# A change to a kernel

A Trainium2 kernel in Tile for eight cores. Each change is traced through the code before it is run; then its result is given, and at the end why.

## The inputs

From the reference program:

~~~python
kernel_name = 'mk_vit_tower_d1_tok_img4096_r4_6351e1'
~~~

The reference program's inputs, by name, type and shape, before any split over the cores:

~~~text
x: bfloat16 [32, 128, 64, 2]
L0_tok_log_dt: bfloat16 [128]
L0_tok_B: bfloat16 [128, 64, 2]
L0_tok_inv_A_real: bfloat16 [128, 64]
L0_tok_A_imag: bfloat16 [128, 64]
L0_attn_weight: bfloat16 [1024, 1024]
L0_attn_bias: bfloat16 [1024]
L0_ffn_W: bfloat16 [1024, 1024]
L0_ffn_b: bfloat16 [1024]
L0_ffn_A: bfloat16 [4, 8, 1024]
L0_ffn_Bm: bfloat16 [4, 1024, 8]
L0_ffn_Wr: bfloat16 [4, 1024]
~~~

## The kernel

This version passes the check below.

~~~python
import math
import numpy as np
from concourse import bass, mybir
from concourse.kernels.custom_comms.operand import get_peer_info
from concourse.libnrt import PhysicalAddress, logical_to_physical_core_id
F32 = mybir.dt.float32
BF = mybir.dt.bfloat16
ACT = mybir.ActivationFunctionType
ALU = mybir.AluOpType
MAGIC = 12582912.0
TWO_PI = 2.0 * math.pi * (1.0 - 5e-7)
EPS = 1e-5
PIECES = (((0, 4), (4, 8)),) * 2 + (((0, 2), (2, 4), (4, 6), (6, 8)),) * 2
STORES = (((0, 8),), ((0, 4), (4, 8)), ((0, 4), (4, 6), (6, 8)), ((0, 2), (2, 4), (4, 6), (6, 8)))
NT = 4
def input_shard_spec():
    c = ("core_a", "core_b", "hbm")
    return {
        "x": (None, c, None, None),
        "L0_tok_log_dt": (c,),
        "L0_tok_B": (c, None, None),
        "L0_tok_inv_A_real": (c, None),
        "L0_tok_A_imag": (c, None),
        "L0_attn_weight": (c, None),
        "L0_ffn_W": (c, None),
        "L0_ffn_b": (c,),
        "L0_ffn_Bm": (None, c, None),
    }
NA, NB = 16, 24
NL = NA + NB
GROUPS = ((0, 4), (4, 4), (8, 8))
def _constants():
    import ml_dtypes
    sgn = np.zeros((128, 5), np.float32)
    sgn[:, 0] = np.where(np.arange(128) % 2 == 0, 1.0, -1.0)
    sgn[:, 1:5] = [-2.0, 2.0, 2.0, -2.0]
    b = np.zeros((128, 256), np.float32)
    b[:, 0:128] = np.eye(128)
    for m in range(64):
        b[2 * m + 1, 128 + 2 * m] = 1.0
        b[2 * m, 128 + 2 * m + 1] = -1.0
    return sgn, b.astype(ml_dtypes.bfloat16)
def kernel(tc, ins, outs):
    nc = tc.nc
    out = outs[0]
    ks_, kb_ = _constants()
    table_s = nc.inline_tensor(ks_, name="s4d_signs")
    table_b = nc.inline_tensor(kb_, name="s4d_consts_bf16")
    from contextlib import ExitStack
    ENG = mybir.EngineType
    X = mybir.AxisListType.X
    with ExitStack() as es:
        pool = es.enter_context(tc.sbuf_pool(name="sb", bufs=1))
        work = es.enter_context(tc.sbuf_pool(name="work", bufs=2))
        ps_mm = es.enter_context(tc.psum_pool(name="ps_mm", bufs=3))
        ps_tr = es.enter_context(tc.psum_pool(name="ps_tr", bufs=2))
        ps_st = es.enter_context(tc.psum_pool(name="ps_st", bufs=2))
        ps_mi = es.enter_context(tc.psum_pool(name="ps_mi", bufs=1))
        es.enter_context(tc.manual_schedule(engines={ENG.PE, ENG.Activation, ENG.DVE, ENG.Pool, ENG.SP}))
        w1n = pool.tile([128, 1024], BF, name="w1n")
        w2n = pool.tile([128, 1024], BF, name="w2n")
        w1t = pool.tile([128, 4, 256], BF, name="w1t")
        w2t = [pool.tile([128, 512], BF, name="w2t0"), pool.tile([128, 640], BF, name="w2t1")]
        W1 = [pool.tile([128, 8, 256], BF, name=f"W1_{i}") for i in range(4)]
        W2 = [pool.tile([128, 8, 512], BF, name="W2_0"), pool.tile([128, 8, 640], BF, name="W2_1")]
        gat = [pool.tile([128, 8, 1024], BF, name=f"gat{t}") for t in range(NT)]
        kon = pool.tile([128, 16, NL], F32, name="kon")
        id16 = pool.tile([16, 16], F32, name="id16")
        sgn = pool.tile([128, 5], F32, name="sgn")
        nat0 = pool.tile([128, 128], F32, name="nat0")
        lags = pool.tile([128, NA + NB], F32, name="lags")
        kob = pool.tile([128, 256], BF, name="kob")
        ldt = pool.tile([16, 1], BF, name="ldt")
        iar = pool.tile([16, 64], BF, name="iar")
        aim = pool.tile([16, 64], BF, name="aim")
        bin_ = pool.tile([16, 128], BF, name="bin_")
        xin = pool.tile([32, 16, 128], BF, name="xin")
        acat = pool.tile([36, 1024], BF, name="acat")
        bmn = pool.tile([128, 33], BF, name="bmn")
        b1 = pool.tile([128, 1024], BF, name="b1")
        nc.sync.dma_start(out=ldt[:], in_=ins["L0_tok_log_dt"][:].unsqueeze(1))
        nc.sync.dma_start(out=iar[:], in_=ins["L0_tok_inv_A_real"][:, :])
        nc.sync.dma_start(out=aim[:], in_=ins["L0_tok_A_imag"][:, :])
        nc.sync.dma_start(out=w1n[:], in_=ins["L0_attn_weight"][:, :])
        nc.sync.dma_start(out=bin_[:], in_=ins["L0_tok_B"][:, :, :].rearrange("h n i -> h (n i)"))
        nc.sync.dma_start(out=kob[:], in_=table_b[:, :])
        nc.sync.dma_start(out=xin[:], in_=ins["x"][:, :, :, :].rearrange("c h n i -> c h (n i)"))
        nc.sync.dma_start(out=sgn[:], in_=table_s[:, :])
        nc.sync.dma_start(out=w2n[:], in_=ins["L0_ffn_W"][:, :])
        nc.sync.dma_start(out=b1[:], in_=ins["L0_attn_bias"][:].partition_broadcast(128))
        nc.sync.dma_start(out=acat[0:32, :], in_=ins["L0_ffn_A"][:, :, :].rearrange("e r i -> (e r) i"))
        nc.sync.dma_start(out=acat[32:36, :], in_=ins["L0_ffn_Wr"][:, :])
        nc.sync.dma_start(out=bmn[:, 0:32].rearrange("p (e r) -> p e r", e=4), in_=ins["L0_ffn_Bm"][:, :, :].rearrange("e o r -> o e r"))
        ones = pool.tile([128, 128], BF, name="ones")
        nc.vector.memset(ones[:], 1.0)
        nc.vector.memset(id16[:], 1.0)
        nc.vector.memset(nat0[:], 0.0)
        nc.vector.memset(nat0[32:33, :].rearrange("p (n i) -> p n i", i=2)[:, :, 1], -0.25)
        nc.vector.memset(kon[:], 0.0)
        nc.vector.memset(kon[32:33, :, NA:NA + 16], 1.0)
        nc.vector.memset(w2t[1][:, 512:640], 0.0)
        nc.sync.dma_start(out=w2t[1][33:34, 512:640], in_=ins["L0_ffn_b"][:].unsqueeze(0))
        nc.gpsimd.affine_select(out=id16[:], in_=id16[:], pattern=[[-1, 16]], base=0, channel_multiplier=1, compare_op=ALU.is_equal, fill=0.0)
        ok = dict(base=0, channel_multiplier=0, allow_small_or_imprecise_dtypes=True)
        nc.gpsimd.iota(lags[:, 0:8], pattern=[[128, 8]], **ok)
        nc.gpsimd.iota(lags[:, 8:16], pattern=[[128, 8]], **{**ok, "base": 1})
        nc.gpsimd.iota(lags[:, 16:32], pattern=[[1, 16]], **ok)
        nc.gpsimd.iota(lags[:, 32:40], pattern=[[16, 8]], **ok)
        nc.gpsimd.affine_select(out=kon[0:16], in_=lags[0:16].unsqueeze(1).to_broadcast([16, 16, NL]), pattern=[[-1, 16], [0, NL]], base=0,
                                channel_multiplier=1, compare_op=ALU.is_equal, fill=0.0)
        idb = kob[:, 0:128]
        swp = kob[:, 128:256]
        NP = sum(len(p) for p in PIECES)
        cc = es.enter_context(
            tc.collective(
                replica_groups=[list(range(8))],
                shared_outs=[w[:] for w in W1 + W2 + gat],
                sems=6 + NP,
            )
        )
        def transposes(c):
            p = ps_tr.tile([128, 1024], BF, name="p_tr", tag="tr")
            for ib in range(8):
                nc.tensor.transpose(p[:, 128 * ib:128 * ib + 128], c[:, 128 * ib:128 * ib + 128], idb)
            return p
        def share(all_, mine, sem):
            inc = cc.remote_dma_broadcast_einops(all_[:], mine, remote_sem=sem, repeat="R p f -> S p R f")
            cc.wait_inc(sem, inc, acquire=[all_[:]])
        p_d = ps_tr.tile([128, 512], F32, name="p_d", tag="tr")
        def warm(n, cols=512, p_d=p_d):
            for i in range(n):
                nc.tensor.matmul(p_d[:, 0:cols].rearrange("p (a b) -> p a b", b=128), lhsT=ones[:], rhs=ones[:].unsqueeze(1).to_broadcast([128, cols // 128, 128]), start=True, stop=True)
        dt = pool.tile([16, 1], F32, name="dt")
        sq = pool.tile([16, 2, 64], F32, name="sq")
        nat1 = pool.tile([16, 128], F32, name="nat1")
        half_pi = pool.tile([128, 1], F32, name="half_pi")
        epst = pool.tile([128, 1], F32, name="epst")
        zs = [pool.tile([128, 128], BF, name=f"z{i}") for i in range(2)]
        for z_ in zs:
            nc.vector.memset(z_[:], 0.0)
        nc.vector.memset(half_pi[:], math.pi / 2)
        nc.vector.memset(epst[:], EPS)
        def dup(ap):
            return ap.unsqueeze(2).to_broadcast([16, 64, 2])
        def prs(ap):
            return ap.rearrange("h (n i) -> h n i", i=2)
        natd = pool.tile([16, 128], F32, name="natd")
        ldtf = pool.tile([16, 1], F32, name="ldtf")
        nc.scalar.activation(dt[:], ldt[:], ACT.Exp)
        nc.vector.tensor_copy(ldtf[:], ldt[:])
        nc.scalar.activation(prs(natd[:]), dup(iar[:]), ACT.Exp, bias=ldtf[:, 0:1])
        nc.scalar.activation(prs(nat1[:]), dup(iar[:]), ACT.Exp)
        nc.vector.tensor_scalar(out=prs(nat0[0:16]), in0=dup(aim[:]), scalar1=dt[:, 0:1], scalar2=1.0 / (2.0 * math.pi), op0=ALU.mult, op1=ALU.mult)
        nc.scalar.activation(sq[:, 0], aim[:], ACT.Square)
        nc.scalar.activation(sq[:, 1], prs(nat1[:])[:, :, 0], ACT.Square)
        p_ar = ps_mi.tile([128, 4, 16], F32, name="p_ar", tag="mi")
        el = [pool.tile([128, n, NL], F32, name=f"el{g}") for g, (_, n) in enumerate(GROUPS)]
        cs = [pool.tile([128, 2, n, NL], F32, name=f"cs{g}") for g, (_, n) in enumerate(GROUPS)]
        ff_ = [pool.tile([128, 2, n * NL], F32, name=f"fr{g}") for g, (_, n) in enumerate(GROUPS)]
        fk = [pool.tile([128, n * NL], F32, name=f"fk{g}") for g, (_, n) in enumerate(GROUPS)]
        p_ang = {}
        def angles(g):
            lo, n = GROUPS[g]
            p_ang[g] = ps_mm.tile([128, n * NL], F32, name=f"p_t{g}", tag="mm")
            nc.tensor.matmul(p_ang[g][:], lhsT=nat0[:], rhs=kon[:, lo:lo + n].rearrange("p h l -> p (h l)"), start=True, stop=True)
        def decay_exponent(g):
            lo, n = GROUPS[g]
            nc.vector.tensor_tensor(out=el[g][:], in0=lags[:].unsqueeze(1).to_broadcast([128, n, NL]),
                                    in1=p_ar[:, 3, lo:lo + n].unsqueeze(2).to_broadcast([128, n, NL]), op=ALU.mult)
        def decay(g):
            nc.scalar.activation(el[g][:], el[g][:], ACT.Exp, scale=-1.0)
        def fraction(g, step=None):
            if step != 1:
                nc.vector.tensor_scalar(out=fk[g][:], in0=p_ang[g][:], scalar1=MAGIC, scalar2=None, op0=ALU.add)
            if step != 0:
                nc.vector.scalar_tensor_tensor(out=ff_[g][:, 1], in0=fk[g][:], scalar=MAGIC, in1=p_ang[g][:], op0=ALU.subtract, op1=ALU.subtract)
        def sin_cos(g):
            f = [ff_[g][:, q].rearrange("p (h l) -> p h l", l=NL) for q in (0, 1)]
            nc.scalar.activation(cs[g][:, 1], f[1], ACT.Sin, scale=-TWO_PI)
            nc.scalar.activation(cs[g][:, 0], f[0], ACT.Sin, scale=-TWO_PI, bias=half_pi[:, 0:1])
        nc.tensor.transpose(p_ar[:, 3], natd[:], id16[:])
        angles(0)
        angles(1)
        decay_exponent(0)
        decay_exponent(1)
        decay(0)
        decay(1)
        p1 = pool.tile([16, 128], F32, name="p1")
        p2 = pool.tile([16, 128], F32, name="p2")
        ff = pool.tile([16, 2, 128], F32, name="ff")
        m2 = pool.tile([16, 128], F32, name="m2")
        nc.gpsimd.tensor_tensor(out=prs(m2[:]), in0=dup(sq[:, 0]), in1=dup(sq[:, 1]), op=ALU.add)
        nc.gpsimd.tensor_tensor(out=p1[:], in0=bin_[:], in1=nat1[:], op=ALU.mult)
        nc.gpsimd.tensor_tensor(out=p2[:], in0=bin_[:], in1=dup(aim[:]), op=ALU.mult)
        nc.gpsimd.tensor_tensor(out=prs(ff[:, 0]), in0=dup(prs(p2[:])[:, :, 1]), in1=dup(prs(p1[:])[:, :, 0]), op=ALU.subtract)
        nc.gpsimd.tensor_tensor(out=prs(ff[:, 1]), in0=dup(prs(p1[:])[:, :, 1]), in1=dup(prs(p2[:])[:, :, 0]), op=ALU.add)
        nc.tensor.transpose(p_ar[:, 2], m2[:], id16[:])
        c1 = pool.tile([128, 1024], BF, name="w1_c")
        nsum = pool.tile([128, 1], F32, name="w1_nsum")
        junk = pool.tile([128, 512], BF, name="junk")
        rm = pool.tile([128, 16], F32, name="rm")
        rm4 = pool.tile([128, 4, 16], F32, name="rm4")
        f4 = pool.tile([128, 4, 16], F32, name="f4")
        nc.vector.tensor_tensor_reduce(out=junk[:], in0=w1n[:, 0:512], in1=w1n[:, 512:1024], scale=-1.0, scalar=0.0, op0=ALU.add, op1=ALU.add, accum_out=nsum[:])
        fraction(0)
        nc.vector.tensor_scalar(out=c1[:, 0:512], in0=w1n[:, 0:512], scalar1=1024.0, scalar2=nsum[:, 0:1], op0=ALU.mult, op1=ALU.add)
        nc.vector.scalar_tensor_tensor(out=ff_[0][:, 0], in0=ff_[0][:, 1], scalar=-1.0, in1=ff_[0][:, 1], op0=ALU.mult, op1=ALU.max)
        nc.vector.reciprocal(rm[:], p_ar[:, 2])
        nc.vector.tensor_scalar(out=c1[:, 512:1024], in0=w1n[:, 512:1024], scalar1=1024.0, scalar2=nsum[:, 0:1], op0=ALU.mult, op1=ALU.add)
        nc.vector.tensor_tensor(out=rm4[:], in0=rm[:].unsqueeze(1).to_broadcast([128, 4, 16]), in1=sgn[:, 1:5].unsqueeze(2).to_broadcast([128, 4, 16]), op=ALU.mult)
        sin_cos(0)
        p_x = ps_tr.tile([128, 512], BF, name="p_x", tag="tr")
        for h in range(16):
            nc.tensor.transpose(p_x[:, 32 * h:32 * h + 32], xin[:, h, :], kob[0:32, 0:32])
        warm(1)
        x1 = pool.tile([128, 512], BF, name="x1")
        nc.scalar.activation(x1[:], p_x[:], ACT.Copy, scale=sgn[:, 0:1])
        p_q = ps_mm.tile([128, 2, 16], F32, name="p_q", tag="mm")
        for q in range(2):
            nc.tensor.transpose(p_q[:, q], ff[:, q], id16[:])
        rib = [pool.tile([128, 2, n, NB], F32, name=f"rib{g}") for g, (_, n) in enumerate(GROUPS)]
        uu = [pool.tile([128, 2, n, 8], F32, name=f"uu{g}") for g, (_, n) in enumerate(GROUPS)]
        ras = {}
        def make_ra(g, eng=nc.vector):
            n = GROUPS[g][1]
            ras[g] = pool.tile([128, 2, n, NA], F32, name=f"ra{g}")
            eng.tensor_tensor(out=ras[g][:], in0=cs[g][:, :, :, 0:NA], in1=el[g][:, :, 0:NA].unsqueeze(1).to_broadcast([128, 2, n, NA]), op=ALU.mult)
        make_ra(0)
        nc.vector.tensor_tensor(out=f4[:].rearrange("p (a b) h -> p a b h", a=2), in0=p_q[:].unsqueeze(1).to_broadcast([128, 2, 2, 16]),
                                in1=rm4[:].rearrange("p (a b) h -> p a b h", a=2), op=ALU.mult)
        p_w = [ps_st.tile([128, 512], BF, name="p_w", tag="st") for _ in range(2)]
        for i in range(2):
            for ib in range(4):
                nc.tensor.transpose(p_w[i][:, 128 * ib:128 * ib + 128], c1[:, 512 * i + 128 * ib:512 * i + 128 * ib + 128], idb)
        warm(1, 256)
        p_x2 = ps_mm.tile([128, 512], F32, name="p_x2", tag="mm")
        x2 = pool.tile([128, 512], BF, name="x2")
        nc.tensor.matmul(p_x2[:], lhsT=swp, rhs=x1[:], start=True, stop=True)
        for i in range(2):
            nc.scalar.mul(w1t[:, 2 * i:2 * i + 2].rearrange("p a b -> p (a b)"), p_w[i][:], 1.0 / 1024.0)
            if i == 0:
                nc.scalar.copy(x2[:], p_x2[:])
        def make_u(g, between=(lambda: None,) * 3, eng=nc.vector):
            lo, n = GROUPS[g]
            sh = [128, 2, n, 8]
            ra = ras[g]
            dr = pool.tile(sh, F32, name=f"dr_{g}")
            u1 = pool.tile(sh, F32, name=f"u1_{g}")
            u2 = pool.tile(sh, F32, name=f"u2_{g}")
            fs = f4[:, :, lo:lo + n]
            eng.tensor_tensor(out=dr[:], in0=ra[:, :, :, 8:16], in1=ra[:, :, :, 0:8], op=ALU.subtract)
            between[0]()
            eng.tensor_tensor(out=u1[:], in0=dr[:, 0].unsqueeze(1).to_broadcast(sh), in1=fs[:, 2:4].unsqueeze(3).to_broadcast(sh), op=ALU.mult)
            eng.tensor_tensor(out=u2[:], in0=dr[:, 1].unsqueeze(1).to_broadcast(sh), in1=fs[:, 1:3].unsqueeze(3).to_broadcast(sh), op=ALU.mult)
            between[1]()
            eng.tensor_tensor(out=uu[g][:], in0=u1[:], in1=u2[:], op=ALU.add)
            between[2]()
        def make_rib(g):
            for q in (1, 0):
                nc.gpsimd.tensor_tensor(out=rib[g][:, q], in0=cs[g][:, q, :, NA:], in1=el[g][:, :, NA:], op=ALU.mult)
        V0, G1, G2 = {}, {}, {}
        def gen(t, engs, step=4, defer=False, between=(), first=None, last=None, gfirst=False):
            i, lo = ((0, 0), (1, 0), (2, 0), (2, 4))[t]
            v0 = work.tile([128, 4, 128], BF, name="v0")
            g1 = work.tile([128, 4, 8, 32], BF, name="g1")
            g2 = work.tile([128, 4, 8, 32], BF, name="g2")
            va = work.tile([128, 4, 8, 16], BF, name="va")
            vb = work.tile([128, 4, 8, 16], BF, name="vb")
            V0[t], G1[t], G2[t] = v0, g1, g2
            ev = {"v": nc.vector, "p": nc.gpsimd}
            vsh = [128, step, 8, 16]
            def v_(eng, v, q, k):
                hs = slice(lo + k, lo + k + step)
                eng.tensor_tensor(out=v[:, k:k + step], in0=rib[i][:, q, hs, 16:24].unsqueeze(3).to_broadcast(vsh),
                                  in1=rib[i][:, q, hs, 0:16].unsqueeze(2).to_broadcast(vsh), op=ALU.mult)
            def g_(eng, g, xx, q, k, n=step):
                gsh = [128, n, 8, 32]
                xv = xx[:, 128 * t + 32 * k:128 * t + 32 * (k + n)].rearrange("p (h c) -> p h c", h=n)
                eng.tensor_tensor(out=g[:, k:k + n], in0=xv.unsqueeze(2).to_broadcast(gsh),
                                  in1=uu[i][:, q, lo + k:lo + k + n, :].unsqueeze(3).to_broadcast(gsh), op=ALU.mult)
            for k in range(0, 4, step):
                w = engs[k // step]
                if not defer or gfirst:
                    g_(ev[w[0]], g1, x1, 0, k)
                    if first and k == 0:
                        first()
                    if gfirst:
                        g_(ev[w[3]], g2, x2, 1, k)
                v_(ev[w[1]], vb, 1, k)
                if last and k + step == 4:
                    last()
                v_(ev[w[2]], va, 0, k)
                if defer and not gfirst:
                    g_(ev[w[0]], g1, x1, 0, k)
                for i_ in between[k // step:k // step + 1]:
                    i_()
                if not gfirst:
                    for kk in range(k, k + step, 2):
                        g_(ev[w[3]], g2, x2, 1, kk, 2)
                def sub(k=k, w=w):
                    ev[w[4]].tensor_tensor(out=v0[:, k:k + step].rearrange("p h l -> p (h l)"), in0=va[:, k:k + step].rearrange("p h a b -> p (h a b)"),
                                           in1=vb[:, k:k + step].rearrange("p h a b -> p (h a b)"), op=ALU.subtract)
                if not defer:
                    sub()
            def finish(step, hs=slice(0, 4)):
                if step == 0:
                    sub()
                    return
                a, b = (g[:, hs].rearrange("p h a b -> p (h a b)") for g in (g1, g2))
                nc.vector.tensor_tensor(out=a, in0=a, in1=b, op=ALU.add)
                G2[t] = None
            return finish
        def share_w1(lo):
            for i in (lo, lo + 1):
                share(W1[i], w1t[:, i], cc.sems[i])
        make_rib(0)
        make_u(0, (lambda: None, lambda: fraction(1, 0), lambda: fraction(1, 1)))
        p_w2 = transposes(w2n)
        p_e = ps_st.tile([128, 512], F32, name="p_e", tag="st")
        warm(1, p_d=p_e)
        angles(2)
        p_a = ps_tr.tile([128, 8, 36], BF, name="p_a", tag="tr")
        at0 = pool.tile([128, 8, 36], BF, name="at0")
        at = pool.tile([128, 8, 36], BF, name="at")
        asum = pool.tile([128, 36], F32, name="asum")
        for ib in range(8):
            nc.tensor.transpose(p_a[:, ib, :], acat[:, 128 * ib:128 * ib + 128], kob[0:36, 0:36])
        gen(0, ("vppvv", "vpppv"), 2, between=(lambda: share_w1(0),))
        share_w1(2)
        def share_w2(i):
            share(W2[i], w2t[i][:], cc.sems[4 + i])
        S = [dict() for _ in range(NT)]
        def rstd_of(stats, name, want_std=None, want_mean=None):
            mv = work.tile([128, 2], F32, name=name + "mv")
            nc.vector.bn_aggr(mv[:], stats[:])
            lv = work.tile([128, 1], F32, name=name + "lv")
            nc.scalar.activation(lv[:], mv[:, 1:2], ACT.Ln, bias=epst[:, 0:1])
            r = work.tile([128, 1], F32, name=name + "r")
            nc.scalar.activation(r[:], lv[:], ACT.Exp, scale=-0.5)
            if want_std is not None:
                nc.scalar.activation(want_std, lv[:], ACT.Exp, scale=0.5)
                nc.scalar.copy(want_mean, mv[:, 0:1])
            return r
        def st(t, fill=None, split=False):
            ht = work.tile([128, 8, 128], BF, name="ht")
            for pr in range(2):
                p_k = ps_st.tile([128, 2, 8, 32], F32, name="p_k", tag="st")
                for j in range(2):
                    hh = 2 * pr + j
                    nc.tensor.matmul(p_k[:, j], lhsT=V0[t][:, hh, :], rhs=G1[t][:, hh], start=True, stop=G2[t] is None)
                    if G2[t] is not None:
                        nc.tensor.matmul(p_k[:, j], lhsT=V0[t][:, hh, :], rhs=G2[t][:, hh], start=False, stop=True)
                hv = ht[:, :, 64 * pr:64 * pr + 64].rearrange("p l (h c) -> p h l c", h=2)
                if split and pr == 1:
                    for l in (slice(0, 2), slice(2, 8)):
                        nc.scalar.copy(hv[:, :, l], p_k[:, :, l])
                else:
                    nc.scalar.copy(hv, p_k[:])
                if fill and pr == 0:
                    fill()
            S[t]["ht"] = ht
        def tr_pe(t):
            ht = S[t]["ht"]
            p_h = ps_tr.tile([128, 1024], BF, name="p_h", tag="tr")
            for ib in range(8):
                nc.tensor.transpose(p_h[:, 128 * ib:128 * ib + 128], ht[:, ib, :], idb)
            S[t]["ph"] = p_h
            S[t]["st1"] = work.tile([128, 2, 6], F32, name="st1")
        def tr_stats(t, i, rstd=True):
            if i < 2:
                nc.vector.bn_stats(S[t]["st1"][:, i, :], S[t]["ph"][:, 512 * i:512 * i + 512])
            if i > 0 and rstd:
                S[t]["r1"] = rstd_of(S[t]["st1"], "a")
        def tr_hb(t, hf):
            if hf == 0:
                S[t]["hb"] = work.tile([128, 1024], F32, name="hb")
            o = slice(512 * hf, 512 * hf + 512)
            nc.vector.tensor_tensor(out=S[t]["hb"][:, o], in0=S[t]["ph"][:, o], in1=b1[:, o], op=ALU.add)
        def attn(t, hf, ibs=range(8)):
            s = S[t]
            if ibs[0] == 0:
                if hf == 0:
                    s["h2"] = work.tile([128, 1024], BF, name="h2")
                s["pm", hf] = ps_mm.tile([128, 512], F32, name="p_m", tag="mm")
            p_m = s["pm", hf]
            for ib in ibs:
                nc.tensor.matmul(
                    p_m[:].rearrange("p (r o) -> p r o", r=4), lhsT=s["ht"][:, ib, :],
                    rhs=W1[ib // 2][:, 4 * hf:4 * hf + 4, 128 * (ib % 2):128 * (ib % 2) + 128],
                    start=(ib == 0), stop=(ib == 7))
        def attn_out(t, hf):
            s = S[t]
            o = slice(512 * hf, 512 * hf + 512)
            nc.vector.scalar_tensor_tensor(out=s["h2"][:, o], in0=s["pm", hf][:], scalar=s["r1"][:, 0:1], in1=s["hb"][:, o], op0=ALU.mult, op1=ALU.add)
        def attn_stats(t, hf, fill=None):
            s = S[t]
            if hf == 0:
                s["st2"] = work.tile([128, 2, 6], F32, name="st2")
            nc.vector.bn_stats(s["st2"][:, hf, :], s["h2"][:, 512 * hf:512 * hf + 512])
            if fill:
                fill()
            if hf == 1:
                s["z"] = zs[t % 2]
                s["r2"] = rstd_of(s["st2"], "b", want_std=s["z"][:, 33:34], want_mean=s["z"][:, 32:33])
        def h2_t(t, copy=nc.vector.tensor_copy, parts=((0, 1),)):
            s = S[t]
            if "h2t" not in s:
                s["h2t"] = work.tile([128, 8, 128], BF, name="h2t")
            for part in parts:
                part = (part,) if isinstance(part, int) else part
                if copy is None:
                    for k, (pool_, tag, c) in enumerate(((ps_tr, "tr", nc.scalar.copy), (ps_st, "st", nc.vector.tensor_copy))):
                        p_t = pool_.tile([128, 256], BF, name="p_t", tag=tag)
                        for ib in (4 * part[0] + 2 * k, 4 * part[0] + 2 * k + 1):
                            nc.tensor.transpose(p_t[:, 128 * (ib % 2):128 * (ib % 2) + 128], s["h2"][:, 128 * ib:128 * ib + 128], idb)
                        c(s["h2t"][:, ib - 1:ib + 1].rearrange("p i t -> p (i t)"), p_t[:])
                    continue
                p_t = ps_tr.tile([128, 512 * len(part)], BF, name="p_t", tag="tr")
                for k, i in enumerate(part):
                    for ib in range(4):
                        o = 512 * k + 128 * ib
                        nc.tensor.transpose(p_t[:, o:o + 128], s["h2"][:, 512 * i + 128 * ib:512 * i + 128 * ib + 128], idb)
                for k, i in enumerate(part):
                    copy(s["h2t"][:, 4 * i:4 * i + 4].rearrange("p i t -> p (i t)"), p_t[:, 512 * k:512 * k + 512])
        def route(t):
            s = S[t]
            p_g = ps_mi.tile([128, 36], F32, name="p_g", tag="mi")
            for ib in range(8):
                nc.tensor.matmul(p_g[:], lhsT=s["h2t"][:, ib, :], rhs=at[:, ib, :], start=(ib == 0), stop=(ib == 7))
            mx = work.tile([128, 1], F32, name="mx")
            nc.vector.reduce_max(mx[:], p_g[:, 32:36], axis=X)
            nm = work.tile([128, 1], F32, name="nm")
            nc.vector.tensor_scalar(out=nm[:], in0=mx[:], scalar1=s["r2"][:, 0:1], scalar2=-1.0, op0=ALU.mult, op1=ALU.mult)
            e = work.tile([128, 4], F32, name="e")
            se = work.tile([128, 1], F32, name="se")
            nc.scalar.activation(e[:], p_g[:, 32:36], ACT.Exp, scale=s["r2"][:, 0:1], bias=nm[:, 0:1], accum_out=se[:])
            s["g"] = (p_g, e, se)
        def gates(t):
            s = S[t]
            p_g, e, se = s["g"]
            rs = work.tile([128, 1], F32, name="rs")
            nc.vector.reciprocal(rs[:], se[:])
            nc.vector.scalar_tensor_tensor(
                out=s["z"][:, 0:32].rearrange("p (e r) -> p e r", e=4), in0=p_g[:, 0:32].rearrange("p (e r) -> p e r", e=4), scalar=rs[:, 0:1],
                in1=e[:].unsqueeze(2).to_broadcast([128, 4, 8]), op0=ALU.mult, op1=ALU.mult)
        def z_t(t):
            s = S[t]
            p_z = ps_mi.tile([128, 128], BF, name="p_z", tag="mi")
            nc.tensor.transpose(p_z[:], s["z"][:], idb)
            s["zt"] = work.tile([128, 128], BF, name="zt")
            nc.scalar.copy(s["zt"][:], p_z[:])
        def ffn(t, c0, c1_, ibs=range(8)):
            s = S[t]
            if ibs[0] == 0:
                s["po", c0] = ps_mm.tile([128, 128 * (c1_ - c0)], F32, name="p_o", tag="mm")
            for ib in ibs:
                nc.tensor.matmul(
                    s["po", c0][:].rearrange("p (r o) -> p r o", r=c1_ - c0), lhsT=s["h2t"][:, ib, :],
                    rhs=W2[ib // 4][:, c0:c1_, 128 * (ib % 4):128 * (ib % 4) + 128],
                    start=(ib == 0), stop=False)
        def ffn_low(t, c0, c1_):
            s = S[t]
            nc.tensor.matmul(s["po", c0][:].rearrange("p (r o) -> p r o", r=c1_ - c0), lhsT=s["zt"][:], rhs=W2[1][:, c0:c1_, 512:640], start=False, stop=True)
        def ffn_out(t, c0, c1_):
            s = S[t]
            for a, b in PIECES[t]:
                if c0 <= a and b <= c1_:
                    nc.vector.scalar_tensor_tensor(out=gat[t][:, 0, 128 * a:128 * b], in0=s["po", c0][:, 128 * (a - c0):128 * (b - c0)], scalar=s["r2"][:, 0:1],
                                                   in1=s["h2"][:, 128 * a:128 * b], op0=ALU.mult, op1=ALU.add)
        def w2_copy(i):
            nc.scalar.copy(w2t[i][:, 0:512], p_w2[:, 512 * i:512 * i + 512])
        def w2_sums():
            p_r = ps_mm.tile([128, 1], F32, name="p_r", tag="mm")
            for ib in range(8):
                nc.tensor.matmul(p_r[:], lhsT=w2t[ib // 4][:, 128 * (ib % 4):128 * (ib % 4) + 128], rhs=ones[:, 0:1], start=(ib == 0), stop=(ib == 7))
            nc.scalar.mul(bmn[:, 32:33], p_r[:], -0.5)
        nc.scalar.activation(ff_[1][:, 0], ff_[1][:, 1], ACT.Abs)
        sin_cos(1)
        w2_copy(0)
        make_rib(1)
        make_ra(1)
        fraction(2, 0)
        def state_0():
            st(0, split=True)
            w2_copy(1)
            fraction(2, 1)
        make_u(1, (state_0, lambda: decay_exponent(2), lambda: None))
        nc.scalar.activation(ff_[2][:, 0], ff_[2][:, 1], ACT.Abs)
        sin_cos(2)
        fin1 = gen(1, ("vpppv",), between=(lambda: share_w2(0),), defer=True)
        fin1(0)
        for hf in range(2):
            attn(0, hf, range(0, 2))
        tr_pe(0)
        w2_sums()
        attn(0, 0, range(2, 4))
        p_b = ps_mi.tile([33, 128], BF, name="p_b", tag="mi")
        nc.tensor.transpose(p_b[:], bmn[:], idb)
        nc.scalar.copy(at0[:], p_a[:])
        nc.scalar.mul(w2t[1][0:33, 512:640], p_b[:], 2.0)
        attn(0, 1, range(2, 4))
        p_s = ps_st.tile([128, 36], F32, name="p_s", tag="st")
        for ib in range(8):
            nc.tensor.matmul(p_s[:], lhsT=ones[:], rhs=at0[:, ib, :], start=(ib == 0), stop=(ib == 7))
        nc.scalar.preload_act_table_set("natural_log_exp_and_others")
        nc.scalar.mul(asum[:], p_s[:], -1.0 / 1024.0)
        decay(2)
        share_w2(1)
        tr_stats(0, 0)
        fin1(1, slice(0, 2))
        fin1(1, slice(2, 4))
        make_rib(2)
        make_ra(2, nc.gpsimd)
        make_u(2, eng=nc.gpsimd)
        nc.gpsimd.tensor_tensor(out=at[:], in0=at0[:], in1=asum[:].unsqueeze(1).to_broadcast([128, 8, 36]), op=ALU.add)
        attn(0, 0, range(4, 8))
        st(1)
        tr_stats(0, 1)
        attn(0, 1, range(4, 8))
        for hf in range(2):
            tr_hb(0, hf)
        for hf in range(2):
            attn_out(0, hf)
        attn(1, 0, range(5))
        h2_t(0, nc.scalar.copy, (0,))
        attn(1, 0, range(5, 7))
        h2_t(0, nc.scalar.copy, (1,))
        attn(1, 0, range(7, 8))
        for hf in range(2):
            attn_stats(0, hf)
        tr_pe(1)
        fin = [None] * NT
        for t in (2, 3):
            fin[t] = gen(t, ("ppppv",), defer=True, gfirst=(t == 2))
        for t in range(NT - 1):
            if t == 0:
                tr_stats(1, 0)
                route(0)
                tr_stats(1, 1, False)
                gates(0)
                ffn(0, 0, 4, range(8))
                z_t(0)
                tr_stats(1, 2)
                attn(1, 1, range(2))
            else:
                attn(t + 1, 0, range(4))
                tr_stats(t + 1, 0)
                route(t)
                tr_stats(t + 1, 1)
                gates(t)
                attn(t + 1, 0, range(4, 8))
            tr_hb(t + 1, 0)
            attn_out(t + 1, 0)
            if t + 2 < NT:
                tr_hb(t + 1, 1)
                attn_stats(t + 1, 0)
                for i in ((0, 1) if t else (1, 0)):
                    fin[t + 2](i)
                if t > 0:
                    ffn(t, 0, 4, range(6))
                    z_t(t)
                    ffn(t, 0, 4, range(6, 8))
                    attn(t + 1, 1, range(1))
                ffn_low(t, 0, 4)
                ffn_out(t, 0, 4)
                attn(t + 1, 1, range(1 if t else 2, 8))
                k = 4 if t else 6
                ffn(t, 4, 8, range(k))
                st(t + 2)
                attn_out(t + 1, 1)
                attn_stats(t + 1, 1)
                ffn(t, 4, 8, range(k, 8))
                ffn_low(t, 4, 8)
                ffn_out(t, 4, 8)
                h2_t(t + 1)
                tr_pe(t + 2)
            else:
                ffn(t, 0, 2)
                z_t(t)
                ffn(t, 2, 4, range(3))
                ffn_low(t, 0, 2)
                ffn_out(t, 0, 2)
                tr_hb(t + 1, 1)
                ffn(t, 2, 4, range(3, 8))
                ffn_low(t, 2, 4)
                ffn_out(t, 2, 4)
                attn_stats(t + 1, 0)
                attn(t + 1, 1)
                h2_t(t + 1, nc.scalar.copy, (0,))
                ffn(t, 4, 6, range(6))
                attn_out(t + 1, 1)
                attn_stats(t + 1, 1, fill=lambda: h2_t(t + 1, None, (1,)))
                ffn(t, 4, 6, range(6, 8))
                ffn_low(t, 4, 6)
                ffn_out(t, 4, 6)
                ffn(t, 6, 8, range(1))
                route(t + 1)
                ffn(t, 6, 8, range(1, 8))
                ffn_low(t, 6, 8)
                gates(t + 1)
                ffn_out(t, 6, 8)
        t = NT - 1
        ffn(t, 0, 2, range(5))
        z_t(t)
        ffn(t, 0, 2, range(5, 8))
        ffn(t, 2, 4, range(1))
        ffn_low(t, 0, 2)
        ffn_out(t, 0, 2)
        ffn(t, 2, 4, range(1, 8))
        ffn_low(t, 2, 4)
        ffn_out(t, 2, 4)
        for c, d in ((4, 6), (6, 8)):
            ffn(t, c, d)
            ffn_low(t, c, d)
            ffn_out(t, c, d)
        pieces = [(t, slice(128 * a, 128 * b)) for t in range(NT) for a, b in PIECES[t]]
        for arm in tc.SwitchCoreId([ENG.Pool], n=128):
            r = arm.logical % 8
            base = arm.logical - r
            pa0 = PhysicalAddress.from_phys(logical_to_physical_core_id(base))
            if r != 0:
                peer = get_peer_info(arm.pa, pa0)
                for i, (t, o) in enumerate(pieces):
                    cc.remote_dma(gat[t][:, r, o], gat[t][:, 0, o], remote_sem=cc.sems[6 + i], pid=peer.peer_pid,
                                  routing_id=peer.peer_routing_id, dma_engine_mask=peer.peer_dma_mask)
            else:
                tot = 0
                for q in range(1, 8):
                    paq = PhysicalAddress.from_phys(logical_to_physical_core_id(base + q))
                    tot += bin(get_peer_info(paq, pa0).peer_dma_mask).count("1")
                for i, (t, o) in enumerate(pieces):
                    cc.wait_inc(cc.sems[6 + i], tot, acquire=[gat[t][:, :, o]])
        ov = out.rearrange("c (r t h) l -> t h c r l", r=8, t=NT)
        pid = nc.sync.partition_id()
        with tc.If(pid == 0):
            for t in range(NT):
                for a, b in STORES[t]:
                    o = slice(128 * a, 128 * b)
                    nc.sync.dma_start(out=ov[t, :, :, :, o], in_=gat[t][:, :, o])
~~~

## The check

Each version is built for the chip and then run in the instruction-level simulator with its race detector on. The run must end, and the outputs must be finite and agree with the reference within bounds. A version can fail by a data race, a semaphore race, a deadlock, NaN or inf, wrong values, a read of memory that it has not written, or a refusal by the build. The simulator fills memory that was never written with NaN and refuses most reads of bytes that still belong to an earlier tile. Tile gives a tile its slot at its first write; tiles of one tag take their slots in the order in which the code first writes them, while other ready work may be reordered; a deadlock over slots is found when the kernel is built.

## Change 1, to the kernel above

~~~diff
--- before.py
+++ after.py
@@ -476,13 +476,17 @@
             nc.scalar.mul(bmn[:, 32:33], p_r[:], -0.5)
         nc.scalar.activation(ff_[1][:, 0], ff_[1][:, 1], ACT.Abs)
         sin_cos(1)
-        w2_copy(0)
+        nc.scalar.copy(at0[:], p_a[:])
         make_rib(1)
         make_ra(1)
         fraction(2, 0)
+        p_s = ps_mi.tile([128, 36], F32, name="p_s", tag="mi")
         def state_0():
             st(0, split=True)
-            w2_copy(1)
+            for i in range(2):
+                w2_copy(i)
+            for ib in range(8):
+                nc.tensor.matmul(p_s[:], lhsT=ones[:], rhs=at0[:, ib, :], start=(ib == 0), stop=(ib == 7))
             fraction(2, 1)
         make_u(1, (state_0, lambda: decay_exponent(2), lambda: None))
         nc.scalar.activation(ff_[2][:, 0], ff_[2][:, 1], ACT.Abs)
@@ -494,14 +498,10 @@
         tr_pe(0)
         w2_sums()
         attn(0, 0, range(2, 4))
+        attn(0, 1, range(2, 4))
         p_b = ps_mi.tile([33, 128], BF, name="p_b", tag="mi")
         nc.tensor.transpose(p_b[:], bmn[:], idb)
-        nc.scalar.copy(at0[:], p_a[:])
         nc.scalar.mul(w2t[1][0:33, 512:640], p_b[:], 2.0)
-        attn(0, 1, range(2, 4))
-        p_s = ps_st.tile([128, 36], F32, name="p_s", tag="st")
-        for ib in range(8):
-            nc.tensor.matmul(p_s[:], lhsT=ones[:], rhs=at0[:, ib, :], start=(ib == 0), stop=(ib == 7))
         nc.scalar.preload_act_table_set("natural_log_exp_and_others")
         nc.scalar.mul(asum[:], p_s[:], -1.0 / 1024.0)
         decay(2)
~~~

### Trace

1. The hunks.
 - `w2_copy(0)` after `sin_cos(1)` becomes `nc.scalar.copy(at0[:], p_a[:])`, an ACT read of the `tr` tile `p_a`.
 - `p_s` moves from `ps_st`, tag `st` (bufs=2), to `ps_mi`, tag `mi` (bufs=1), and is declared before `state_0`.
 - `state_0` now runs both `w2_copy` calls and the eight `p_s` matmuls before `fraction(2, 1)`.
 - `attn(0, 1, range(2, 4))` moves ahead of `p_b`. The old `at0` copy and old `p_s` block go. `nc.scalar.mul(asum[:], p_s[:], ...)` stays after the `p_b` lines.

2. `at0` copy. `p_a` is written by eight transposes of `acat` before `gen(0, ...)`, so all [128, 8, 36] of it exist before the ACT copy. ACT may read PSUM and writes SBUF bf16 here, which is legal. `at0` is next read by the `p_s` matmuls in `state_0`, and later by the Pool op producing `at`; both follow the copy in the code. No unwritten read arises.

3. `w2_copy(0)` moved. It writes `w2t[0][:, 0:512]` from `p_w2[:, 0:512]`. Readers: `share_w2(0)`, called inside `gen(1, ...)`, and `w2_sums()`. `state_0` runs inside `make_u(1, ...)`, which precedes both. `p_w2` keeps its `tr` slot until `w2_copy(1)`, also in `state_0`; the next `tr` tile is `p_h` from `tr_pe(0)`, later in the code. This closes.

4. PSUM space and operand rules. The pools hold 3 + 2 + 2 + 1 = 8 banks, unchanged. `p_s` is [128, 36] F32, 144 bytes a partition, within one 2 KiB bank. Its group has start at ib 0 and stop at ib 7, alone in its bank. Legal.

5. Order of `mi` tiles by first write: `p_ar` (transposes of `natd` and `m2`), then `p_s` (`state_0`), then `p_b`, then `p_g` and `p_z` per tile t. With bufs=1 each must wait until the one before has seen its last accessor.

6. Does `p_s` wait for something PE itself holds back? Readers of `p_ar`: `decay_exponent(0)` and `(1)`, `reciprocal(rm, p_ar[:, 2])`, and `decay_exponent(2)`, called as `between[1]` of `make_u(1, ...)`, after `state_0`. So the first `p_s` matmul waits for a DVE op that the code writes later. DVE order there: `dr`, `fraction(2, 1)`, `u1`, `u2`, `decay_exponent(2)`. `fraction(2, 1)` needs `fk[2]` and `p_ang[2]`, the latter written by `angles(2)` much earlier on PE. `u1` and `u2` need `dr` and `f4`. None needs a PE instruction after the `p_s` matmuls. With engines advancing separately, PE only stalls until `decay_exponent(2)` ends, so this edge alone makes no cycle.

7. Does `p_b` get its slot? `p_b`'s first write is `nc.tensor.transpose(p_b[:], bmn[:], idb)`. It needs `p_s` released. The only reader of `p_s` is `nc.scalar.mul(asum[:], p_s[:], -1.0 / 1024.0)`. On ACT the code order is: `bmn` multiply in `w2_sums`, then `nc.scalar.mul(w2t[1][0:33, 512:640], p_b[:], 2.0)`, then `preload_act_table_set`, then the `asum` multiply.

8. Edges of step 7: transpose into `p_b` waits for the `asum` multiply (slot of `mi`); the `asum` multiply sits behind the `w2t[1]` multiply on ACT; the `w2t[1]` multiply reads `p_b`, so waits for the transpose. That is a closed ring.

9. Can ACT take the `asum` multiply early? The kernel enters `tc.manual_schedule(engines={ENG.PE, ENG.Activation, ENG.DVE, ENG.Pool, ENG.SP})`, naming ACT and PE, so the written order on these engines is taken as the issue order. The Trainium skill's PSUM page states that the ScalarE queue is strict FIFO, so the hardware cannot lift the later multiply over the waiting one either. In the text before the change `p_s` lay in tag `st`, and `p_b` needed only `p_ar`, whose last reader came earlier, so no ring existed there. A second slot for `mi` would be needed to break it, and `ps_mi` has bufs=1.

10. Remaining places. `attn(0, 1, range(2, 4))` ahead of `p_b` writes its own open `mm` bank and reads `W1[1]`; PE order within the group is kept (0–1, 2–3, 4–7). Dropping a tile from `st` leaves `p_k` tiles of `st(1)` waiting only on earlier `p_k` tiles read by ACT copies already written before. No fault there.

11. Weighing: the ring of step 8 holds on every schedule that keeps the written ACT order, and is met in slot allocation, before any data is computed. The cross-order wait of step 6 is harmless by itself, and would point to the same failure if the builder were stricter. The forecast is a deadlock over the single `mi` slot, found at the build.

Verdict before the run: it deadlocks (chance of passing: 4 in 100).

### Result

The version deadlocked.

~~~text
concourse.bass_interp.DeadlockException: Deadlock detected!
Tile p_b_441 (needed by I-442, InstMatmult from kernel.py::503) is waiting for a slot of tag 'mi' of pool 'ps_mi' (bufs=1); all of that tag's slots are held by p_s_360.
If the tiles on a line above must be live at the same time, raise bufs= for their tag or give some of them another tag.
Core 0, ins I-443, InstActivation from kernel.py::504 deadlocked waiting for instruction I-442, InstMatmult from kernel.py::503 to complete in instruction I-443
Core 0, ins I-444, InstLoadActFuncSet from kernel.py::505 deadlocked waiting for instruction I-443, InstActivation from kernel.py::504 to start in instruction I-444
Core 0, ins I-445, InstActivation from kernel.py::506 deadlocked waiting for instruction I-444, InstLoadActFuncSet from kernel.py::505 to start in instruction I-445
Core 0, ins I-446, InstActivation from kernel.py::171 deadlocked waiting for instruction I-445, InstActivation from kernel.py::506 to start in instruction I-446
Core 0, ins I-447, InstRemoteDMABroadcastHostgenTriggerAnt from kernel.py::127 deadlocked waiting for instruction I-443, InstActivation from kernel.py::504 to complete in instruction I-447
Core 0, ins I-448, InstRemoteWaitInc from kernel.py::128 deadlocked waiting for instruction I-447, InstRemoteDMABroadcastHostgenTriggerAnt from kernel.py::127 to complete in instruction I-448
Core 0, ins I-452, InstTensorTensor from kernel.py::260 deadlocked waiting for instruction I-446, InstActivation from kernel.py::171 to complete in instruction I-452
Core 0, ins I-452, InstTensorTensor from kernel.py::260 deadlocked waiting for instruction I-448, InstRemoteWaitInc from kernel.py::128 to start in instruction I-452
Core 0, ins I-453, InstTensorTensor from kernel.py::260 deadlocked waiting for instruction I-446, InstActivation from kernel.py::171 to complete in instruction I-453
Core 0, ins I-453, InstTensorTensor from concourse/k
~~~

## Trying a fix

Steps 7 to 9 found this ring: `p_b_441`, needed by I-442, lacks the `mi` slot held by `p_s_360`; I-443 awaits I-442, and I-445, the `asum` multiply, is stuck behind I-444. A repair must read `p_s` on ACT before `p_b`; this keeps the early `p_s` and both pools' sizes.

~~~diff
--- before.py
+++ after.py
@@ -500,9 +500,9 @@
         attn(0, 0, range(2, 4))
         attn(0, 1, range(2, 4))
+        nc.scalar.mul(asum[:], p_s[:], -1.0 / 1024.0)
         p_b = ps_mi.tile([33, 128], BF, name="p_b", tag="mi")
         nc.tensor.transpose(p_b[:], bmn[:], idb)
         nc.scalar.mul(w2t[1][0:33, 512:640], p_b[:], 2.0)
         nc.scalar.preload_act_table_set("natural_log_exp_and_others")
-        nc.scalar.mul(asum[:], p_s[:], -1.0 / 1024.0)
         decay(2)
         share_w2(1)
~~~

The `asum` multiply then needs only the `p_s` matmuls, issued in `state_0`, and it frees the single `mi` slot before the transpose into `p_b`. The `p_s` matmuls themselves wait for `decay_exponent(2)`, which needs nothing later on PE or ACT. The value of `asum` is unchanged and its Pool reader still follows. The remaining risk is a second slot wait in `tr`, `st` or `mm` that the first stop hid; the counts there show none. Chance of passing: 92 in 100.

The patched version passed the check.

The run confirms that the ring is gone and that no second deadlock lay behind it; the patched version was not run on a chip. The try says that a repair "must read `p_s` on ACT before `p_b`"; that is too strict, since giving `p_s` another tag, which the message also proposes, would take it out of the `mi` slot as well. The patch cures the fault, with `bufs=1` and the early `p_s` matmuls kept, and gives up no part of the change. By the code, the `asum` multiply could also stand in `state_0`, right after those matmuls. No run tested any hunk alone.

## Why change 1 failed

A single slot passes on only when its tile's last reader has run, so that reader may not stand, in its engine's written order, behind work that needs the next tile. The rule comes from `bufs=1` together with `tc.manual_schedule`. Before the change `p_s` held a slot of another pool, so its late reader on ACT kept nothing from `p_b`.

On a chip. The build stops while the instructions are being ordered, so no program exists and nothing reaches a chip.

The trace in hindsight. The forecast was right, and by the true cause: steps 7 and 8 decided it.

One claim is false. Step 9 says "A second slot for `mi` would be needed to break it". The patched version keeps `bufs=1` and only moves the `asum` multiply ahead of the `p_b` work.

Step 9's inference that the written ACT order is kept is confirmed: I-444 waits for I-443 to start, and I-445 for I-444. Step 6's finding, that the wait of `p_s` for `decay_exponent(2)` is harmless, is borne out: the message shows `p_s_360` holding its slot, and the patched version passes with the same wait. Step 11's remark about a "stricter" builder was a guess.

To carry over. When a tile is put into a tag with bufs=1 under `tc.manual_schedule`, check that each of its accesses is written, on its own engine, ahead of every instruction of that engine that depends, directly or through other engines, on the next tile of that tag.
